# Graph attention layer over normalized node features with a scattered edge mask

A Trainium2 kernel in raw Bass, and a series of changes to it. Each change is traced through the code, then its result is given.

The kernel normalizes 384 node rows, applies ReLU, transposes the result on PE and projects it with float32 operands split into high and low parts, where ACT makes the high part, except for half of the first slab, which DVE copies, and DVE or Pool makes the low part. Weight slabs stream through three `raw` slots into a ring of split slabs. Edges become values that Pool scatters into two DRAM arrays, and these are loaded back and merged into an additive mask. Heads are then taken in pairs: PE makes scores, DVE adds the mask and takes the row extreme, ACT exponentiates, Pool normalizes, and PE transposes the probabilities and multiplies them with the values before the output projection. Each engine runs its own instruction stream, and explicit semaphores order every exchange through SBUF and the eight PSUM banks.

## The inputs

The reference program's inputs, by name, type and shape:

~~~text
x: float32 [384, 1024]
src: int32 [6528]
dst: int32 [6528]
edge_type_5: int32 [6528]
L0_gnn_edge_type_weights: float32 [4]
L0_gnn_wq: float32 [1024, 1024]
L0_gnn_bq: float32 [1024]
L0_gnn_wk: float32 [1024, 1024]
L0_gnn_bk: float32 [1024]
L0_gnn_wv: float32 [1024, 1024]
L0_gnn_bv: float32 [1024]
L0_gnn_wiq: float32 [1024, 1024]
L0_gnn_biq: float32 [1024]
L0_gnn_wik: float32 [1024, 1024]
L0_gnn_bik: float32 [1024]
L0_gnn_wiv: float32 [1024, 1024]
L0_gnn_biv: float32 [1024]
L0_gnn_wo: float32 [1024, 1024]
L0_gnn_bo: float32 [1024]
~~~

## The kernel

This version passes the check below. Parts that the changes do not touch are left out, as marked.

~~~python
from contextlib import ExitStack
import numpy as np
import concourse.bass as bass
from concourse import mybir
F32 = mybir.dt.float32
F32R = mybir.dt.float32r
F16 = mybir.dt.float16
BF16 = mybir.dt.bfloat16
I32 = mybir.dt.int32
ALU = mybir.AluOpType
ACT = mybir.ActivationFunctionType
P = 128
N = 384
F = 1024
H = 16
D = F // H
NT = N // P
KT = F // P
PAIRS = H // 2
E = 6528
ET = E // P
EG = 4
GROUPS = -(-ET // EG)
DST_ROW = 64
NW = 3 + 3 + 1
SLABS = NW * KT
HALF = 512
GS = F // HALF
KS = KT // GS
RAW = 3
RING = 4
AHEAD = RING - 1
EPS = 1e-5
LOW = -3.0e38
SCALE = 1.0 / float(np.sqrt(D))
UNWRITTEN = -1.0
assert SCALE == 0.125 and H * D == F and ET * P == E
V0, VV0, Q0, K0, QK0, O0 = 0, KT, 2 * KT, 3 * KT, 4 * KT, 6 * KT
BQ, BK, BV, BIQ, BIK, BIV = (n * KT for n in range(6))
WARM = [18, 4, 3]
TILES_AHEAD = 3
UNITS_FROM = 2
CHAIN = (NT + ET) // 2
LATE = CHAIN - NT
UNIT_ORDER = [6, 0, 7, 1, 8, 2, 9, 3, 10, 4, 11, 5, 12]
assert 2 * CHAIN == NT + ET and LATE == 6 * EG and sorted(UNIT_ORDER) == list(range(GROUPS))
LO_ALL = QK0 + TILES_AHEAD + 3
def tiles_of(group):
    return range(group * EG, min((group + 1) * EG, ET))
def gat_kernel(nc, slabs, x, edge_cols, edge_rows, edge_weights, biases, bo, out):
    with ExitStack() as ctx:
        def sb(name, shape, dt):
            return ctx.enter_context(nc.sbuf_tensor(name, shape, dt))
        def sem(name):
            return ctx.enter_context(nc.semaphore(name))
# ... lines 56 to 67 left out
        q2_lo = sb("q2_lo", [P, 2, N], F32R)
        k2_hi = sb("k2_hi", [P, 2, N], F32R)
        k2_lo = sb("k2_lo", [P, 2, N], F32R)
        work = sb("work", [P, NT * N + N], F32)
        prob = sb("prob", [P, 3, NT, N], F32)
        pt_hi = sb("pt_hi", [P, NT, N], F32R)
        pt_lo = sb("pt_lo", [P, NT, N], F32R)
        work2 = sb("work2", [P, NT * N + N], F32)
        bias = sb("bias", [P, 6 * KT], F32)
        cols_i = sb("cols_i", [P, 3, ET], I32)
        cols = sb("cols", [P, 2, ET], F32)
        rows_i = sb("rows_i", [ET, 2, P], I32)
        key_row = sb("key_row", [ET, P], F32)
        key = sb("key", [P, ET], F32)
        later = sb("later", [P, ET], F32)
        junk = sb("junk", [P, 2, P], BF16)
        key_dump = sb("key_dump", [P, ET], F32)
        live = sb("live", [P, ET], F32)
        cell = sb("cell", [P, ET], I32)
        dump = sb("dump", [P, ET], F32)
        self_cell = sb("self_cell", [P, NT], I32)
        type3 = sb("type3", [P, ET], I32)
        cls_e = sb("cls_e", [P, ET], I32)
        value = sb("value", [P, ET], F32)
        value_part = sb("value_part", [P, 2, ET], F32)
# ... lines 93 to 112 left out
                 [prob[:, 2], work2[:, 0:NT * N].rearrange("p (t n) -> p t n", n=N)]]
        mask_late = prob[:, 1]
        mask_part = prob[:, 0]
        cells = [nc.dram_tensor(f"cells{c}", (N * N + P, 1), F32) for c in range(2)]
        key_rows = nc.dram_tensor("key_rows", (1, E), F32)
        def key_copy(pos):
            first, n = [(work2, 0), (work2, 4), (work2, 8), (work, 0), (work, 4), (work, 8), (prob, 19), (prob, 23),
                        (prob, 3), (prob, 7), (prob, 11), (prob, 15), (prob, 0)][pos], len(tiles_of(UNIT_ORDER[pos])) * P
            flat = prob[:, :, :, :].rearrange("p a t n -> p (a t n)") if first[0] is prob else first[0]
            return flat[:, first[1] * P:first[1] * P + n]
        def cell_rows(c):
            return cells[c][0:N * N, :].rearrange("(t p n) a -> p t (n a)", p=P, n=N)
        bank = [ctx.enter_context(nc.psum_tensor(f"bank{i}", [P, HALF], F32)) for i in range(8)]
        h_bank = [bank[5], bank[4], bank[7], bank[6], bank[0], bank[1], bank[2], bank[5]]
        tile_bank = bank[3:5]
        v2_bank = [bank[5:8], bank[0:3]]
        pair_bank = bank[3]
        head_bank = bank[4]
        cut = HALF + HALF // 2
        out_pieces = [(0, n, slice(0, HALF), bank[b][:, :]) for n, b in enumerate((3, 2, 5))]
        out_pieces += [(1, n, slice(HALF, F), bank[b][:, :]) for n, b in enumerate((6, 0))]
        out_pieces += [(1, 2, slice(HALF, cut), bank[1][:, 0:cut - HALF]), (1, 2, slice(cut, F), bank[7][:, 0:F - cut])]
        edges_in, rows_in, small_in, y_in = sem("edges_in"), sem("rows_in"), sem("small_in"), sem("y_in")
        ew_in = sem("ew_in")
        x_in = [[sem(f"x_in{t}_{b}") for b in range(2)] for t in range(NT)]
        slab_in = [sem(f"slab_in{r}") for r in range(RAW)]
        const_step, iota_ok, above_ok = sem("const_step"), sem("iota_ok"), sem("above_ok")
        dump_ok, ident_ok, fill_ok = sem("dump_ok"), sem("ident_ok"), sem("fill_ok")
        edge_step, key_row_ok, keys_out, later_ok, value_ok = (
            sem("edge_step"), sem("key_row_ok"), sem("keys_out"), sem("later_ok"), sem("value_ok"))
        keys_in = [sem(f"keys_in{i}") for i in range(GROUPS)]
        value_step, live_ok, cell_ok = sem("value_step"), sem("live_ok"), sem("cell_ok")
        filled = sem("filled")
        scattered = [sem(f"scattered{c}") for c in range(2)]
        mask_in = sem("mask_in")
        sp_step, sp_in, sp_exp, sp_ln, sp_ok = sem("sp_step"), sem("sp_in"), sem("sp_exp"), sem("sp_ln"), sem("sp_ok")
        mask_step, mask_ok = sem("mask_step"), sem("mask_ok")
        stats_step, stats_agg, var_ok, rstd_ok, shift_ok, h_ok = (
            sem("stats_step"), sem("stats_agg"), sem("var_ok"), sem("rstd_ok"), sem("shift_ok"), sem("h_ok"))
        var_last_ok, h_step, h_last_ok = sem("var_last_ok"), sem("h_step"), sem("h_last_ok")
        h_turned, h_hi, h_lo = sem("h_turned"), sem("h_hi"), sem("h_lo")
        half_hi, half_lo, early_hi = sem("half_hi"), sem("half_lo"), sem("early_hi")
        slab_hi, slab_lo, slab_lo_dve, slab_used = sem("slab_hi"), sem("slab_lo"), sem("slab_lo_dve"), sem("slab_used")
        tile_hi, tile_lo = sem("tile_hi"), sem("tile_lo")
        v2_done, v2_hi, v2_lo = sem("v2_done"), sem("v2_hi"), sem("v2_lo")
        score_done, masked = sem("score_done"), sem("masked")
        exp_done, inv_ok, prob_ok = sem("exp_done"), sem("inv_ok"), sem("prob_ok")
        pt_done, pt_hi_ok, pt_lo_ok = sem("pt_done"), sem("pt_hi_ok"), sem("pt_lo_ok")
        head_done, half_ok, head_sum, head_hi, head_lo = (
            sem("head_done"), sem("half_ok"), sem("head_sum"), sem("head_hi"), sem("head_lo"))
        y_ok, out_done, out_ok, stored = sem("y_ok"), sem("out_done"), sem("out_ok"), sem("stored")
        def score_bank(c):
            return bank[(0, 1, 7, 2, 5, 6)[c]]
        def pt_bank(h, m):
            return bank[((0, 1, 7), (2, 5, 6))[h % 2 if h < H - 4 else 0][m]]
        block = ctx.enter_context(nc.Block())
        def tile_place(t):
            stage, j = t // KT, t % KT
            if stage < 3:
                hi, lo, b = [(b_hi, b_lo, BV), (b_hi, b_lo, BQ), (c_hi, c_lo, BK)][stage]
                return hi[:, j, :], lo[:, j, :], b + j, tile_bank[t % 2]
            pair = (t - 3 * KT) // 2
            hi, lo, b = [(q2_hi, q2_lo, BIQ), (k2_hi, k2_lo, BIK)][t % 2]
            return hi[:, pair % 2, :], lo[:, pair % 2, :], b + pair, bank[4] if t - 3 * KT in (1, 3) else pair_bank
        def split_place(s):
            j = s - O0 - KS
            if j < 0:
                return w_hi[:, s % RING, :], w_lo[:, s % RING, :]
            hi, lo = (b_hi, b_lo) if j < 3 else (c_hi, c_lo)
            part = slice(j % 3 * F, (j % 3 + 1) * F)
            return tuple(a[:, :, :].rearrange("p k n -> p (k n)")[:, part] for a in (hi, lo))
        def wait_split_place(eng, s):
            if s >= O0 + KS:
                eng.wait_ge(slab_used, O0)
            elif s >= RING:
                eng.wait_ge(slab_used, s - RING + 1)
        def lo_by_vector(s):
            return 2 <= s < LO_ALL
        def lo_count(s):
            return sum(lo_by_vector(r) == lo_by_vector(s) for r in range(s + 1))
        def wait_lo(eng, s):
            eng.wait_ge(slab_lo_dve if lo_by_vector(s) else slab_lo, lo_count(s))
        def slabs_of_step(j):
            return [range(38 + 2 * j, 39 + 2 * j), range(39 + 2 * j, 40 + 2 * j)] if j < PAIRS - 2 else [
                range(50 + 3 * (j - 6), 51 + 3 * (j - 6)), range(51 + 3 * (j - 6), 53 + 3 * (j - 6))]
        def chunk_at(j, n, x):
            return 6 * j + 2 * n + x
        def slab_of(t):
            return t if t < KT else t + KT
        def rows_of(h):
            own = (h % 2) * D
            return slice(own, own + D), slice(D - own, 2 * D - own)
# ... lines 205 to 207 left out
        def _(sp_eng):
            for t in range(NT):
                sp_eng.dma_start(x_sb[:, t, 0:HALF], x[t * P:(t + 1) * P, 0:HALF]).then_inc(x_in[t][0], 16)
            def load_keys(pos):
                unit = UNIT_ORDER[pos]
                part = key_rows[0:1, unit * EG * P:(unit * EG + len(tiles_of(unit))) * P]
                sp_eng.dma_start(key_copy(pos), part.to_broadcast([P, len(tiles_of(unit)) * P])).then_inc(
                    keys_in[pos], 16)
            for s in range(SLABS):
# ... lines 217 to 223 left out
                if s == 1:
# ... lines 225 to 227 left out
                    for i in range(2):
                        sp_eng.dma_start(rows_i[:, i, :], edge_rows[i * DST_ROW:i * DST_ROW + ET, :]).then_inc(rows_in, 16)
                    sp_eng.dma_start(cols_i[:], edge_cols).then_inc(edges_in, 16)
                if s == 2:
# ... lines 232 to 254 left out
        def _(pool):
            nc.gpsimd.iota(iota[:], pattern=[[1, N]], base=0, channel_multiplier=0,
                           allow_small_or_imprecise_dtypes=True).then_inc(iota_ok, 1)
            nc.gpsimd.memset(above[:], 1.0).then_inc(const_step, 1)
            nc.gpsimd.memset(ident[:], 0.0).then_inc(const_step, 1)
            nc.gpsimd.memset(minus_half[:], -0.5).then_inc(const_step, 1)
            nc.gpsimd.iota(dump[:], pattern=[[0, ET]], base=N * N, channel_multiplier=1,
                           allow_small_or_imprecise_dtypes=True).then_inc(dump_ok, 1)
            for t in range(NT):
                nc.gpsimd.iota(self_cell[:, t:t + 1], pattern=[[0, 1]], base=t * P * (N + 1),
                               channel_multiplier=N + 1).then_inc(dump_ok, 1)
            pool.wait_ge(const_step, 3)
            nc.gpsimd.affine_select(out=above[:], in_=above[:], compare_op=ALU.is_gt, fill=0.0,
                                    base=0, pattern=[[1, P]], channel_multiplier=-1).then_inc(above_ok, 1)
            nc.gpsimd.affine_select(out=ident[:], in_=ident[:], compare_op=ALU.not_equal, fill=1.0,
                                    base=0, pattern=[[-1, P]], channel_multiplier=1).then_inc(ident_ok, 1)
            for c in range(2):
                nc.gpsimd.memset(prob[:, c], (LOW, UNWRITTEN)[c]).then_inc(fill_ok, 1)
            for t in range(NT):
                if t < NT - 1:
                    pool.wait_ge(stats_agg, t + 1)
                    nc.gpsimd.tensor_scalar(var_eps[:, t:t + 1], mean_var[:, t, 1:2], EPS, 0.0, ALU.add,
                                            ALU.add).then_inc(var_ok, 1)
                if t < NT - 1:
                    pool.wait_ge(var_ok, t + 1)
                else:
                    pool.wait_ge(var_last_ok, 1)
                nc.gpsimd.tensor_tensor(rstd[:, t:t + 1], var_eps[:, t:t + 1], minus_half[:, 0:1],
                                        ALU.pow).then_inc(rstd_ok, 1)
                if t < NT - 1:
                    pool.wait_ge(rstd_ok, t + 1)
                    nc.gpsimd.tensor_scalar(shift[:, t:t + 1], mean_var[:, t, 0:1], rstd[:, t:t + 1], -1.0, ALU.mult,
                                            ALU.mult).then_inc(shift_ok, 1)
            def split_lo(s):
                pool.wait_ge(slab_hi, s)
                hi, lo = split_place(s)
                nc.gpsimd.tensor_tensor(lo, raw[:, s % RAW, :], hi.bitcast(F32), ALU.subtract).then_inc(slab_lo, 1)
            def pair_lo_part(pair):
                pool.wait_ge(head_hi, pair + 1)
                nc.gpsimd.tensor_tensor(a_lo[:, pair, :], head_out, a_hi[:, pair, :].bitcast(F32),
                                        ALU.subtract).then_inc(head_lo, 1)
            pool.wait_ge(h_last_ok, 2)
            for b in range(2):
                half = slice(b * HALF, (b + 1) * HALF)
                pool.wait_ge((half_hi, early_hi)[b], 1)
                nc.gpsimd.tensor_tensor(w_lo[:, 0, half], raw[:, 0, half], w_hi[:, 0, half].bitcast(F32),
                                        ALU.subtract).then_inc((half_lo, slab_lo)[b], 1)
            def scatter(i, c):
                if i == 0:
                    pool.wait_ge(filled, 32)
                    pool.wait_ge(sp_ok, 1)
                    pool.wait_ge(dump_ok, 1 + NT)
                else:
                    pool.wait_ge(scattered[c], 16 * i)
                if c == 0 and i < NT:
                    nc.gpsimd.indirect_dma_start(
                        out=cells[0][:, :], out_offset=bass.IndirectOffsetOnAxis(ap=self_cell[:, i:i + 1], axis=0),
                        in_=sp[:, 1, 3:4], in_offset=None).then_inc(scattered[0], 16)
                    return
                t = i - NT if c == 0 else LATE + i
                pool.wait_ge(value_ok, 1)
                pool.wait_ge(cell_ok, UNIT_ORDER.index(t // EG) + 1)
                nc.gpsimd.indirect_dma_start(
                    out=cells[c][:, :], out_offset=bass.IndirectOffsetOnAxis(ap=cell[:, t:t + 1], axis=0),
                    in_=value[:, t:t + 1], in_offset=None).then_inc(scattered[c], 16)
            split_lo(1)
            done = 0
# ... lines 322 to 324 left out
            for c in range(2):
                pool.wait_ge(scattered[c], 16 * CHAIN)
                pool.dma_start((mask, mask_late)[c], cell_rows(c)).then_inc(mask_in, 16)
            def norm_part(j, n):
                for x in range(2):
                    c = 2 * n + x
                    pool.wait_ge(inv_ok, chunk_at(j, n, x) + 1)
                    nc.gpsimd.tensor_scalar(probs[j % 2][x][:, n, :], probs[j % 2][x][:, n, :],
                                            row_inv[:, j % 2, c:c + 1], 1.0, ALU.mult, ALU.mult).then_inc(prob_ok, 1)
            for j in range(PAIRS):
                first, second = slabs_of_step(j)
# ... lines 336 to 345 left out
        def _(act):
            def split_hi(s):
                act.wait_ge(slab_in[s % RAW], 16 * (s // RAW + 1))
                wait_split_place(act, s)
                nc.scalar.activation(split_place(s)[0], raw[:, s % RAW, :], ACT.Copy).then_inc(slab_hi, 1)
            def tile_hi_part(t):
                hi, _, b, psum = tile_place(t)
                act.wait_ge(slab_used, slab_of(t) + 1)
                nc.scalar.activation(hi, psum[:, 0:N], ACT.Identity, bias=bias[:, b:b + 1]).then_inc(tile_hi, 1)
            def first_slab_hi():
                half = slice(0, HALF)
                act.wait_ge(slab_in[0], 16)
                nc.scalar.activation(w_hi[:, 0, half], raw[:, 0, half], ACT.Copy).then_inc(half_hi, 1)
            for t in range(NT):
                act.dma_start(x_sb[:, t, HALF:F], x[t * P:(t + 1) * P, HALF:F]).then_inc(x_in[t][1], 16)
            for t in range(NT):
                if t == NT - 1:
                    first_slab_hi()
                if t < NT - 1:
                    act.wait_ge(shift_ok, t + 1)
                    nc.scalar.activation(x_sb[:, t, :], x_sb[:, t, :], ACT.Relu, scale=rstd[:, t:t + 1],
                                         bias=shift[:, t:t + 1]).then_inc(h_ok, 1)
                else:
                    act.wait_ge(h_step, 1)
                    act.wait_ge(rstd_ok, NT)
                    part = slice(0, HALF // 2)
                    nc.scalar.activation(x_sb[:, t, part], x_sb[:, t, part], ACT.Copy,
                                         scale=rstd[:, t:t + 1]).then_inc(h_ok, 1)
            for k in range(KT):
                act.wait_ge(h_turned, k + 1)
                nc.scalar.activation(a_hi[:, k, :], h_bank[k][:, 0:N], ACT.Copy).then_inc(h_hi, 1)
                if k == KT // 2 - 1:
                    split_hi(1)
            for s in range(2, AHEAD):
                split_hi(s)
            act.wait_ge(sp_in, 1)
            nc.scalar.activation(sp[:, 2, :], sp[:, 1, :], ACT.Exp).then_inc(sp_exp, 1)
            act.wait_ge(small_in, 16)
            for s in range(QK0 + TILES_AHEAD):
                if s < 2:
                    tile_hi_part(s)
                split_hi(s + AHEAD)
                if s < VV0:
                    if s >= 2:
# ... lines 390 to 396 left out
                elif s < Q0:
                    g, k = (s - VV0) // KS, (s - VV0) % KS
                    if k == KS - 1:
                        for t in range(NT):
# ... lines 401 to 405 left out
                            nc.scalar.activation(
                                v2[:, t, g * pairs:(g + 1) * pairs, 0:4:3, :],
                                v2_bank[g][t][:, :].rearrange("p (a b d) -> p a b d", b=2, d=D),
                                ACT.Copy).then_inc(v2_hi, 1)
                else:
                    tile_hi_part(s - KT)
            def pair_hi_part(pair):
                act.wait_ge(head_sum, 2 * pair + 2)
                nc.scalar.activation(a_hi[:, pair, :], head_out, ACT.Copy).then_inc(head_hi, 1)
            def exp_part(j, n):
                for x in range(2):
                    c = 2 * n + x
                    act.wait_ge(masked, chunk_at(j, n, x) + 1)
                    nc.scalar.activation(probs[j % 2][x][:, n, :], probs[j % 2][x][:, n, :], ACT.Exp, scale=-1.0,
                                         bias=neg_max[:, j % 2, c:c + 1],
                                         accum_out=row_sum[:, j % 2, c:c + 1]).then_inc(exp_done, 1)
            def pt_hi_part(h, m):
                act.wait_ge(pt_done, h * NT + m + 1)
                nc.scalar.activation(pt_hi[:, m, :], pt_bank(h, m)[:, 0:N], ACT.Copy).then_inc(pt_hi_ok, 1)
            def half_part(h):
                own, other = rows_of(h)
                act.wait_ge(head_done, h + 1)
                b = BIV + h // 2
                nc.scalar.activation(half_sum[own, :], head_bank[other, 0:N], ACT.Identity,
                                     bias=bias[own, b:b + 1]).then_inc(half_ok, 1)
# ... lines 431 to 461 left out
        def _(dve):
            def edge_keys():
                dve.wait_ge(edges_in, 16)
                nc.vector.tensor_copy(cols[:], cols_i[:, 0:2, :]).then_inc(edge_step, 1)
                nc.vector.tensor_scalar(type3[:], cols_i[:, 2, :], 3, None, ALU.add).then_inc(edge_step, 1)
                dve.wait_ge(edge_step, 2)
                nc.vector.scalar_tensor_tensor(key[:], cols[:, 0, :], float(N), cols[:, 1, :],
                                               op0=ALU.mult, op1=ALU.add).then_inc(edge_step, 1)
                nc.vector.tensor_scalar(cls_e[:], type3[:], 3, None, ALU.bitwise_and).then_inc(edge_step, 1)
                dve.wait_ge(dump_ok, 1)
                dve.wait_ge(edge_step, 4)
                nc.vector.tensor_tensor(key_dump[:], key[:], dump[:], ALU.subtract).then_inc(edge_step, 1)
            def edge_sign():
                dve.wait_ge(ew_in, 16)
                nc.vector.tensor_scalar(sp[:, 0, :], ew[:], -1.0, None, ALU.mult).then_inc(sp_step, 1)
                nc.vector.tensor_scalar(sp[:, 4, :], ew[:], 0.0, None, ALU.max).then_inc(sp_step, 1)
                dve.wait_ge(sp_step, 1)
                nc.vector.tensor_tensor(sp[:, 1, :], sp[:, 0, :], ew[:], ALU.min).then_inc(sp_in, 1)
            def edge_unit_later(pos):
                tiles = tiles_of(UNIT_ORDER[pos])
                dve.wait_ge(keys_in[pos], 16)
                dve.wait_ge(above_ok, 1)
                for i, t in enumerate(tiles):
                    turn = pos * EG + i
                    if turn >= 2:
                        dve.wait_ge(later_ok, turn - 1)
                    nc.vector.scalar_tensor_tensor(
                        junk[:, turn % 2, :], key_copy(pos)[:, i * P:(i + 1) * P], key[:, t:t + 1], above[:],
                        op0=ALU.is_equal, op1=ALU.mult, accum_out=later[:, t:t + 1]).then_inc(later_ok, 1)
            def edge_unit_cells(pos):
                tiles = tiles_of(UNIT_ORDER[pos])
                a, b = tiles[0], tiles[-1] + 1
                dve.wait_ge(later_ok, min(pos * EG + EG, ET))
                nc.vector.scalar_tensor_tensor(live[:, a:b], later[:, a:b], 0.0, key_dump[:, a:b],
                                               op0=ALU.is_equal, op1=ALU.mult).then_inc(live_ok, 1)
                dve.wait_ge(live_ok, pos + 1)
                nc.vector.tensor_tensor(cell[:, a:b], live[:, a:b], dump[:, a:b], ALU.add).then_inc(cell_ok, 1)
            def edge_unit(pos):
                edge_unit_later(pos)
                edge_unit_cells(pos)
            def edge_values():
                dve.wait_ge(sp_ln, 1)
                dve.wait_ge(sp_step, 2)
                nc.vector.tensor_tensor(sp[:, 0, :], sp[:, 3, :], sp[:, 4, :], ALU.add).then_inc(sp_step, 1)
                dve.wait_ge(sp_step, 3)
                nc.vector.tensor_scalar(sp[:, 1, :], sp[:, 0, :], 1.0 / SCALE, None, ALU.mult).then_inc(sp_ok, 1)
                dve.wait_ge(sp_ok, 1)
                nc.vector.tensor_scalar(value_part[:, 0, :], cls_e[:], 0.0, sp[:, 1, 0:1], ALU.is_equal,
                                        ALU.mult).then_inc(value_step, 1)
                for c in range(1, 4):
                    last, into = value_part[:, (c - 1) % 2, :], value if c == 3 else value_part[:, c % 2, :]
                    dve.wait_ge(value_step, 2 * c - 1)
                    nc.vector.tensor_scalar(live[:], cls_e[:], float(c), sp[:, 1, c:c + 1], ALU.is_equal,
                                            ALU.mult).then_inc(value_step, 1)
                    dve.wait_ge(value_step, 2 * c)
                    nc.vector.tensor_tensor(into[:, :], live[:], last, ALU.add).then_inc(
                        value_step if c < 3 else value_ok, 1)
                dve.wait_ge(value_ok, 1)
            for t in range(NT):
                for b in range(2):
                    dve.wait_ge(x_in[t][b], 16)
                    nc.vector.bn_stats(stats[:, t, b, :], x_sb[:, t, b * HALF:(b + 1) * HALF]).then_inc(stats_step, 1)
                dve.wait_ge(stats_step, 2 * (t + 1))
                nc.vector.bn_aggr(mean_var[:, t, :], stats[:, t, :, :]).then_inc(stats_agg, 1)
                if t == NT - 1:
                    dve.wait_ge(stats_agg, NT)
                    nc.vector.tensor_scalar(var_eps[:, t:t + 1], mean_var[:, t, 1:2], EPS, None, ALU.add).then_inc(var_last_ok, 1)
            for b in range(2):
                h_last = x_sb[:, NT - 1, b * HALF:(b + 1) * HALF]
                nc.vector.tensor_scalar(h_last, h_last, mean_var[:, NT - 1, 0:1], 0.0, ALU.subtract,
                                        ALU.max).then_inc(h_step, 1)
            dve.wait_ge(rstd_ok, NT)
            dve.wait_ge(h_step, 2)
            for part in (slice(HALF // 2, HALF), slice(HALF, F)):
                h_last = x_sb[:, NT - 1, part]
                nc.vector.tensor_scalar(h_last, h_last, rstd[:, NT - 1:NT], None, ALU.mult).then_inc(h_last_ok, 1)
            def tile_lo_part(t):
                hi, lo, b, psum = tile_place(t)
                dve.wait_ge(tile_hi, t + 1)
                nc.vector.scalar_tensor_tensor(lo, psum[:, 0:N], bias[:, b:b + 1], hi.bitcast(F32),
                                               op0=ALU.add, op1=ALU.subtract).then_inc(tile_lo, 1)
            def pair_lo_part(pair):
                dve.wait_ge(head_hi, pair + 1)
                nc.vector.tensor_tensor(a_lo[:, pair, :], head_out, a_hi[:, pair, :].bitcast(F32),
                                        ALU.subtract).then_inc(head_lo, 1)
            def split_lo(s):
                dve.wait_ge(slab_hi, s)
                hi, lo = split_place(s)
                nc.vector.tensor_tensor(lo, raw[:, s % RAW, :], hi.bitcast(F32), ALU.subtract).then_inc(slab_lo_dve, 1)
            def build_mask():
                dve.wait_ge(mask_in, 32)
                nc.vector.scalar_tensor_tensor(mask_part, mask_late, 0.0, mask, op0=ALU.is_lt,
                                               op1=ALU.mult).then_inc(mask_step, 1)
                dve.wait_ge(mask_step, 1)
                nc.vector.scalar_tensor_tensor(mask, mask_late, 0.0, mask_part, op0=ALU.max,
                                               op1=ALU.add).then_inc(mask_ok, 1)
            for k in range(KT):
                dve.wait_ge(h_hi, k + 1)
                nc.vector.tensor_tensor(a_lo[:, k, :], h_bank[k][:, 0:N], a_hi[:, k, :].bitcast(F32),
                                        ALU.subtract).then_inc(h_lo, 1)
                if k == 0:
                    dve.wait_ge(slab_in[0], 16)
                    nc.vector.tensor_copy(w_hi[:, 0, HALF:F], raw[:, 0, HALF:F]).then_inc(early_hi, 1)
                if k == KT // 2:
                    dve.wait_ge(rows_in, 32)
                    nc.vector.scalar_tensor_tensor(key_row[:], rows_i[:, 0, :], float(N), rows_i[:, 1, :],
                                                   op0=ALU.mult, op1=ALU.add).then_inc(key_row_ok, 1)
            edge_sign()
            for s in range(2, AHEAD):
                split_lo(s)
            for s in range(QK0 + TILES_AHEAD):
# ... lines 573 to 599 left out
            def max_part(j, n):
                for x in range(2):
                    c, at = 2 * n + x, chunk_at(j, n, x)
                    dve.wait_ge(score_done, at + 1)
                    if at == 0:
                        dve.wait_ge(mask_ok, 1)
                    if at == 6:
                        dve.wait_ge(y_ok, NT)
                    nc.vector.tensor_tensor_reduce(
                        out=probs[j % 2][x][:, n, :], in0=score_bank(c)[:, 0:N], in1=mask[:, n, :], scale=-SCALE,
                        scalar=3.4e38, op0=ALU.add, op1=ALU.min,
                        accum_out=neg_max[:, j % 2, c:c + 1]).then_inc(masked, 1)
            def inv_part(j, n):
                for x in range(2):
                    c = 2 * n + x
                    dve.wait_ge(exp_done, chunk_at(j, n, x) + 1)
                    nc.vector.reciprocal(row_inv[:, j % 2, c:c + 1], row_sum[:, j % 2, c:c + 1]).then_inc(inv_ok, 1)
            def pt_lo_part(h, m):
                dve.wait_ge(pt_hi_ok, h * NT + m + 1)
                nc.vector.tensor_tensor(pt_lo[:, m, :], pt_bank(h, m)[:, 0:N], pt_hi[:, m, :].bitcast(F32),
                                        ALU.subtract).then_inc(pt_lo_ok, 1)
            def head_part(h):
                own, _ = rows_of(h)
                dve.wait_ge(half_ok, h + 1)
                if h >= 2:
                    dve.wait_ge(head_lo, h // 2)
                nc.vector.tensor_tensor(head_out[own, :], head_bank[own, 0:N], half_sum[own, :],
                                        ALU.add).then_inc(head_sum, 1)
            def y_part(t):
                dve.wait_ge(y_in, 16 * (NT + 1))
                nc.vector.tensor_tensor(y[:, t, :], y[:, t, :], bo_sb, ALU.add).then_inc(y_ok, 1)
# ... lines 631 to 666 left out
            for i, (_, n, cols_out, psum) in enumerate(out_pieces):
                dve.wait_ge(out_done, i + 1)
                nc.vector.tensor_tensor(y[:, n, cols_out], psum, y[:, n, cols_out], ALU.add).then_inc(out_ok, 1)
        @block.tensor
        def _(pe):
            def products(psum, w, a, first, last):
                nc.tensor.matmul(psum, w[0], a[0], start=first, stop=False)
                nc.tensor.matmul(psum, w[1], a[0], start=False, stop=False)
                return nc.tensor.matmul(psum, w[0], a[1], start=False, stop=last)
            def split_slab(s):
                wait_lo(pe, s)
                return split_place(s)
            def tile(t, a_h, a_l, ks=range(KT)):
# ... lines 680 to 689 left out
                if k == KT - 1:
                    mm.then_inc(slab_used, 1)
            def moving(s, base, a_h, a_l, banks, done):
                hi, lo = split_slab(s)
                g, part = (s - base) // KS, (s - base) % KS
                for n in range(NT):
                    m = slice(n * P, (n + 1) * P)
                    for b in range(GS):
                        k, c = part * GS + b, slice(b * HALF, (b + 1) * HALF)
                        mm = products(banks[g][n][:, :], (a_h[:, k, m], a_l[:, k, m]), (hi[:, c], lo[:, c]),
                                      k == 0, k == KT - 1)
                    if n == NT - 1:
                        mm.then_inc(slab_used, 1)
                    elif part == KS - 1:
                        mm.then_inc(done, 1)
            def warm(n):
                for _ in range(n):
                    nc.tensor.matmul(tile_bank[0][:, 0:N], above[:], iota[:], start=True, stop=True)
            def turn_h(k, t):
                mm = nc.tensor.transpose(h_bank[k][:, t * P:(t + 1) * P], x_sb[:, t, k * P:(k + 1) * P], ident[:])
                if t == NT - 1:
                    mm.then_inc(h_turned, 1)
            pe.wait_ge(iota_ok, 1)
            pe.wait_ge(above_ok, 1)
            warm(WARM[0])
            pe.wait_ge(ident_ok, 1)
            for t in range(NT - 1):
                pe.wait_ge(h_ok, t + 1)
                for k in range(KT - 1):
                    turn_h(k, t)
                warm(WARM[t + 1])
            pe.wait_ge(h_ok, NT)
            for k in range(2):
                turn_h(k, NT - 1)
            pe.wait_ge(h_last_ok, 1)
            for k in range(2, KT // 2):
                turn_h(k, NT - 1)
            def first_tile():
                hi, lo = split_place(0)
                psum = tile_place(0)[3][:, 0:N]
                def product(w, a, k, last=False):
                    return nc.tensor.matmul(psum, w[:, k * P:(k + 1) * P], a[:, k, :], start=(k == 0 and w is hi and a is a_hi),
                                            stop=last)
                for k in range(KT):
                    if k == KT // 2:
                        wait_lo(pe, 0)
                    pe.wait_ge(h_hi, k + 1)
                    product(hi, a_hi, k)
                    if k >= 2:
                        product(lo, a_hi, k)
                    if k == 0:
                        pe.wait_ge(h_last_ok, 2)
                        for late in range(KT // 2, KT - 1):
                            turn_h(late, NT - 1)
                    pe.wait_ge(h_lo, k + 1)
                    mm = product(hi, a_lo, k, k == KT - 1)
                    if k == 0:
                        for t in range(NT):
                            turn_h(KT - 1, t)
                    if k == 1:
                        pe.wait_ge(half_lo, 1)
                        for early in range(2):
                            product(lo, a_hi, early)
                mm.then_inc(slab_used, 1)
            first_tile()
            for t in range(KT):
                if t >= 1:
                    tile(t, a_hi, a_lo)
            for s in range(VV0, Q0):
                if s - VV0 < KS:
                    pe.wait_ge(tile_lo, (s - VV0 + 1) * GS)
# ... lines 761 to 763 left out
            def pair_tile(t, ks=range(KT)):
                if t % 2 == 0:
                    tile(t, b_hi, b_lo, ks)
                else:
                    tile(t, c_hi, c_lo, ks)
            def scores(j, n):
# ... lines 770 to 774 left out
                for p, (q, k) in enumerate(((q2_hi, k2_hi), (q2_hi, k2_lo), (q2_lo, k2_hi))):
                    for x in range(2):
# ... lines 777 to 779 left out
                        if p == 2:
                            mm.then_inc(score_done, 1)
            def turn_probs(h):
                pe.wait_ge(prob_ok, chunk_at(h // 2, NT - 1, h % 2) + 1)
                j, turn = h // 2 + 1, h % 2 if h < H - 4 else 0
                for m in range(NT):
                    if j < PAIRS:
                        pe.wait_ge(masked, chunk_at(j, (turn * NT + m) // 2, (turn * NT + m) % 2) + 1)
                    for n in range(NT):
                        mm = nc.tensor.transpose(pt_bank(h, m)[:, n * P:(n + 1) * P],
                                                 probs[h // 2 % 2][h % 2][:, n, m * P:(m + 1) * P], ident[:])
                    mm.then_inc(pt_done, 1)
            def heads_values(h):
                pair = h // 2
                if h >= 1:
                    pe.wait_ge(head_sum, h)
                else:
                    pe.wait_ge(tile_lo, 3 * KT + 4)
                for m in range(NT):
                    pe.wait_ge(pt_lo_ok, h * NT + m + 1)
                    w = v2[:, m, pair, 2 * (h % 2):2 * (h % 2) + 2, :]
                    nc.tensor.matmul(head_bank[:, 0:N], w, pt_hi[:, m, :], start=(m == 0), stop=False)
                    mm = nc.tensor.matmul(head_bank[:, 0:N], w, pt_lo[:, m, :], start=False, stop=(m == NT - 1))
                mm.then_inc(head_done, 1)
            def out_part(piece, ks):
                g, n, cols_out, psum = out_pieces[piece]
# ... lines 806 to 870 left out
def kernel(x, src, dst, edge_type_5, L0_gnn_edge_type_weights, L0_gnn_wq, L0_gnn_bq, L0_gnn_wk, L0_gnn_bk,
# ... lines 872 to 875 left out
    def stay(w):
        return np.asarray(w).reshape(KT, P, KT, P).transpose(0, 3, 2, 1).reshape(KT, P, F)
    def move(w):
        return np.asarray(w).reshape(GS, HALF, KS, GS, P).transpose(0, 2, 4, 3, 1).reshape(KT, P, F)
# ... lines 880 to 894 left out
    args = [nc.dram_tensor(name, a.shape, mybir.dt.from_np(a.dtype), kind="ExternalInput").ap()
            for name, a in arrays.items()]
    out = nc.dram_tensor("out_y", (N, F), F32, kind="ExternalOutput").ap()
# ... lines 898 to 900 left out
~~~

## The check

Each version is built for the chip and then run in the instruction-level simulator with its race detector on. The run must end, and the outputs must be finite and agree with the reference within bounds. A version can fail by a data race (a PSUM bank conflict among them), a semaphore race, a deadlock, NaN or inf, wrong values, a read of memory that it has not written, or a refusal by the build. The simulator fills memory that was never written with NaN and refuses most reads of bytes that still belong to an earlier tile.

## Change 1, to the kernel above

~~~diff
--- before.py
+++ after.py
@@ -122,8 +122,11 @@
             return flat[:, first[1] * P:first[1] * P + n]
         def cell_rows(c):
             return cells[c][0:N * N, :].rearrange("(t p n) a -> p t (n a)", p=P, n=N)
-        bank = [ctx.enter_context(nc.psum_tensor(f"bank{i}", [P, HALF], F32)) for i in range(8)]
-        h_bank = [bank[5], bank[4], bank[7], bank[6], bank[0], bank[1], bank[2], bank[5]]
+        bank_low = ctx.enter_context(nc.psum_tensor("bank_low", [P, NT, HALF], F32))
+        bank = [bank_low[:, i, :] for i in range(NT)]
+        bank += [ctx.enter_context(nc.psum_tensor(f"bank{i}", [P, HALF], F32)) for i in range(NT, 8)]
+        slack = slice(N, HALF)
+        h_bank = [bank[5], bank[4], bank[7], bank[6], bank[0], bank[1], bank[2]]
         tile_bank = bank[3:5]
         v2_bank = [bank[5:8], bank[0:3]]
         pair_bank = bank[3]
@@ -166,6 +169,10 @@
         def pt_bank(h, m):
             return bank[((0, 1, 7), (2, 5, 6))[h % 2 if h < H - 4 else 0][m]]
         block = ctx.enter_context(nc.Block())
+        def turned_h(k):
+            return h_bank[k][:, 0:N] if k < KT - 1 else bank_low[:, :, slack]
+        def h_columns(a, k):
+            return a[:, k, :] if k < KT - 1 else a[:, k, :].rearrange("p (t n) -> p t n", n=P)
         def tile_place(t):
             stage, j = t // KT, t % KT
             if stage < 3:
@@ -373,7 +380,7 @@
                                          scale=rstd[:, t:t + 1]).then_inc(h_ok, 1)
             for k in range(KT):
                 act.wait_ge(h_turned, k + 1)
-                nc.scalar.activation(a_hi[:, k, :], h_bank[k][:, 0:N], ACT.Copy).then_inc(h_hi, 1)
+                nc.scalar.activation(h_columns(a_hi, k), turned_h(k), ACT.Copy).then_inc(h_hi, 1)
                 if k == KT // 2 - 1:
                     split_hi(1)
             for s in range(2, AHEAD):
@@ -557,7 +564,7 @@
                                                op1=ALU.add).then_inc(mask_ok, 1)
             for k in range(KT):
                 dve.wait_ge(h_hi, k + 1)
-                nc.vector.tensor_tensor(a_lo[:, k, :], h_bank[k][:, 0:N], a_hi[:, k, :].bitcast(F32),
+                nc.vector.tensor_tensor(h_columns(a_lo, k), turned_h(k), h_columns(a_hi, k).bitcast(F32),
                                         ALU.subtract).then_inc(h_lo, 1)
                 if k == 0:
                     dve.wait_ge(slab_in[0], 16)
@@ -706,7 +713,8 @@
                 for _ in range(n):
                     nc.tensor.matmul(tile_bank[0][:, 0:N], above[:], iota[:], start=True, stop=True)
             def turn_h(k, t):
-                mm = nc.tensor.transpose(h_bank[k][:, t * P:(t + 1) * P], x_sb[:, t, k * P:(k + 1) * P], ident[:])
+                place = h_bank[k][:, t * P:(t + 1) * P] if k < KT - 1 else bank[t][:, slack]
+                mm = nc.tensor.transpose(place, x_sb[:, t, k * P:(k + 1) * P], ident[:])
                 if t == NT - 1:
                     mm.then_inc(h_turned, 1)
             pe.wait_ge(iota_ok, 1)
@@ -715,7 +723,7 @@
             pe.wait_ge(ident_ok, 1)
             for t in range(NT - 1):
                 pe.wait_ge(h_ok, t + 1)
-                for k in range(KT - 1):
+                for k in range(KT):
                     turn_h(k, t)
                 warm(WARM[t + 1])
             pe.wait_ge(h_ok, NT)
@@ -739,13 +747,10 @@
                         product(lo, a_hi, k)
                     if k == 0:
                         pe.wait_ge(h_last_ok, 2)
-                        for late in range(KT // 2, KT - 1):
+                        for late in range(KT // 2, KT):
                             turn_h(late, NT - 1)
                     pe.wait_ge(h_lo, k + 1)
                     mm = product(hi, a_lo, k, k == KT - 1)
-                    if k == 0:
-                        for t in range(NT):
-                            turn_h(KT - 1, t)
                     if k == 1:
                         pe.wait_ge(half_lo, 1)
                         for early in range(2):
~~~

The last transposed block of h moves from `bank[5]` to the `slack` columns of banks 0 to 2, now one tensor `bank_low`, and its transposes are issued with the others. Two things are to be checked: whether PE, ACT and DVE accesses to the banks of `bank_low` are kept apart wherever they must be, and whether `turned_h` and `h_columns` pair every column with its place in `a_hi` and `a_lo`.

`h_bank[6]` is `bank[2]`, so ACT's copy at `k == 6` reads columns 0 to 383 of that bank once `act.wait_ge(h_turned, k + 1)` sees 7. `turn_h` increments `h_turned` once per block, at `t == NT - 1`. Blocks 0 to 3 bring it to 4, and `for late in range(KT // 2, KT):` issues the last transposes of blocks 4 to 7. Block 6 makes it 7; block 7 follows directly and writes `bank[2][:, slack]`, columns 384 to 511.

Count 7 releases ACT without covering block 7, so an ACT read and a PE write share bank 2 unordered. The Trainium skill's PSUM page forbids two engines on one bank and quadrant at once, disjoint columns included. A second fault comes later in ACT's order: its copy at `k == 7` reads banks 0 to 2 with no wait on `h_lo`, while DVE may still read `h_bank[4]` to `h_bank[6]`.

The columns pair correctly. `bank[t][:, slack]` holds columns 128t to 128t + 127 of the block, and `"p (t n) -> p t n"` addresses the same ones. The version has a data race.

Verdict: it fails with a data race.

Result: the version failed with a data race.

~~~text
PsumBankConflict: PSUM bank conflict (core 0): Activation READ(bank_low) and the earlier PE WRITE(bank_low) both use PSUM bank 2, partitions 0-31, and nothing orders them: the earlier instruction is PE instruction #50 and engine Activation is only synchronized with PE instructions through #49. Two engines may not access one 2048-byte PSUM bank within the same 32-partition quadrant at the same time, reads included and whether or not their bytes overlap (here partitions 0-127 on PE and 0-127 on Activation): the bank is one single-ported RAM per partition and the hardware does not arbitrate. On trn2 the NEFF runs to completion and NRT reports TRAINIUM_NC_ERROR_TYPE_PSUM_COLLISION (NRT_EXEC_COMPLETED_WITH_ERR, code 1004), a colliding read can return corrupted data and a colliding Activation or DVE write is mostly dropped; measured for every pairing of a PE write, an Activation read or write and a DVE read or write in one block, clean across quadrants and across banks. Order the two with a semaphore wait, or put them on different banks. (neuron-cc's scheduler fences such pairs, in a pass concourse does not run; Tile serializes the accesses to each PSUM bank.)
[cut]
~~~

## Change 2, to the kernel above

~~~diff
--- before.py
+++ after.py
@@ -122,8 +122,11 @@
             return flat[:, first[1] * P:first[1] * P + n]
         def cell_rows(c):
             return cells[c][0:N * N, :].rearrange("(t p n) a -> p t (n a)", p=P, n=N)
-        bank = [ctx.enter_context(nc.psum_tensor(f"bank{i}", [P, HALF], F32)) for i in range(8)]
-        h_bank = [bank[5], bank[4], bank[7], bank[6], bank[0], bank[1], bank[2], bank[5]]
+        bank_low = ctx.enter_context(nc.psum_tensor("bank_low", [P, NT, HALF], F32))
+        bank = [bank_low[:, i, :] for i in range(NT)]
+        bank += [ctx.enter_context(nc.psum_tensor(f"bank{i}", [P, HALF], F32)) for i in range(NT, 8)]
+        slack = slice(N, HALF)
+        h_bank = [bank[5], bank[4], bank[7], bank[6], bank[0], bank[1], bank[2]]
         tile_bank = bank[3:5]
         v2_bank = [bank[5:8], bank[0:3]]
         pair_bank = bank[3]
@@ -149,7 +152,7 @@
         mask_step, mask_ok = sem("mask_step"), sem("mask_ok")
         stats_step, stats_agg, var_ok, rstd_ok, shift_ok, h_ok = (
             sem("stats_step"), sem("stats_agg"), sem("var_ok"), sem("rstd_ok"), sem("shift_ok"), sem("h_ok"))
-        var_last_ok, h_step, h_last_ok = sem("var_last_ok"), sem("h_step"), sem("h_last_ok")
+        h_step, h_last_ok = sem("h_step"), sem("h_last_ok")
         h_turned, h_hi, h_lo = sem("h_turned"), sem("h_hi"), sem("h_lo")
         half_hi, half_lo, early_hi = sem("half_hi"), sem("half_lo"), sem("early_hi")
         slab_hi, slab_lo, slab_lo_dve, slab_used = sem("slab_hi"), sem("slab_lo"), sem("slab_lo_dve"), sem("slab_used")
@@ -166,6 +169,10 @@
         def pt_bank(h, m):
             return bank[((0, 1, 7), (2, 5, 6))[h % 2 if h < H - 4 else 0][m]]
         block = ctx.enter_context(nc.Block())
+        def turned_h(k):
+            return h_bank[k][:, 0:N] if k < KT - 1 else bank_low[:, :, slack]
+        def h_columns(a, k):
+            return a[:, k, :] if k < KT - 1 else a[:, k, :].rearrange("p (t n) -> p t n", n=P)
         def tile_place(t):
             stage, j = t // KT, t % KT
             if stage < 3:
@@ -275,10 +282,7 @@
                     pool.wait_ge(stats_agg, t + 1)
                     nc.gpsimd.tensor_scalar(var_eps[:, t:t + 1], mean_var[:, t, 1:2], EPS, 0.0, ALU.add,
                                             ALU.add).then_inc(var_ok, 1)
-                if t < NT - 1:
-                    pool.wait_ge(var_ok, t + 1)
-                else:
-                    pool.wait_ge(var_last_ok, 1)
+                pool.wait_ge(var_ok, t + 1)
                 nc.gpsimd.tensor_tensor(rstd[:, t:t + 1], var_eps[:, t:t + 1], minus_half[:, 0:1],
                                         ALU.pow).then_inc(rstd_ok, 1)
                 if t < NT - 1:
@@ -373,7 +377,7 @@
                                          scale=rstd[:, t:t + 1]).then_inc(h_ok, 1)
             for k in range(KT):
                 act.wait_ge(h_turned, k + 1)
-                nc.scalar.activation(a_hi[:, k, :], h_bank[k][:, 0:N], ACT.Copy).then_inc(h_hi, 1)
+                nc.scalar.activation(h_columns(a_hi, k), turned_h(k), ACT.Copy).then_inc(h_hi, 1)
                 if k == KT // 2 - 1:
                     split_hi(1)
             for s in range(2, AHEAD):
@@ -525,7 +529,7 @@
                 nc.vector.bn_aggr(mean_var[:, t, :], stats[:, t, :, :]).then_inc(stats_agg, 1)
                 if t == NT - 1:
                     dve.wait_ge(stats_agg, NT)
-                    nc.vector.tensor_scalar(var_eps[:, t:t + 1], mean_var[:, t, 1:2], EPS, None, ALU.add).then_inc(var_last_ok, 1)
+                    nc.vector.tensor_scalar(var_eps[:, t:t + 1], mean_var[:, t, 1:2], EPS, None, ALU.add).then_inc(var_ok, 1)
             for b in range(2):
                 h_last = x_sb[:, NT - 1, b * HALF:(b + 1) * HALF]
                 nc.vector.tensor_scalar(h_last, h_last, mean_var[:, NT - 1, 0:1], 0.0, ALU.subtract,
@@ -557,7 +561,7 @@
                                                op1=ALU.add).then_inc(mask_ok, 1)
             for k in range(KT):
                 dve.wait_ge(h_hi, k + 1)
-                nc.vector.tensor_tensor(a_lo[:, k, :], h_bank[k][:, 0:N], a_hi[:, k, :].bitcast(F32),
+                nc.vector.tensor_tensor(h_columns(a_lo, k), turned_h(k), h_columns(a_hi, k).bitcast(F32),
                                         ALU.subtract).then_inc(h_lo, 1)
                 if k == 0:
                     dve.wait_ge(slab_in[0], 16)
@@ -706,7 +710,8 @@
                 for _ in range(n):
                     nc.tensor.matmul(tile_bank[0][:, 0:N], above[:], iota[:], start=True, stop=True)
             def turn_h(k, t):
-                mm = nc.tensor.transpose(h_bank[k][:, t * P:(t + 1) * P], x_sb[:, t, k * P:(k + 1) * P], ident[:])
+                place = h_bank[k][:, t * P:(t + 1) * P] if k < KT - 1 else bank[t][:, slack]
+                mm = nc.tensor.transpose(place, x_sb[:, t, k * P:(k + 1) * P], ident[:])
                 if t == NT - 1:
                     mm.then_inc(h_turned, 1)
             pe.wait_ge(iota_ok, 1)
@@ -715,7 +720,7 @@
             pe.wait_ge(ident_ok, 1)
             for t in range(NT - 1):
                 pe.wait_ge(h_ok, t + 1)
-                for k in range(KT - 1):
+                for k in range(KT):
                     turn_h(k, t)
                 warm(WARM[t + 1])
             pe.wait_ge(h_ok, NT)
@@ -739,13 +744,10 @@
                         product(lo, a_hi, k)
                     if k == 0:
                         pe.wait_ge(h_last_ok, 2)
-                        for late in range(KT // 2, KT - 1):
+                        for late in range(KT // 2, KT):
                             turn_h(late, NT - 1)
                     pe.wait_ge(h_lo, k + 1)
                     mm = product(hi, a_lo, k, k == KT - 1)
-                    if k == 0:
-                        for t in range(NT):
-                            turn_h(KT - 1, t)
                     if k == 1:
                         pe.wait_ge(half_lo, 1)
                         for early in range(2):
~~~

The last transposed block of h moves into the `slack` columns of `bank_low`, and DVE's last `var_eps` write now increments `var_ok` in place of `var_last_ok`. Two things are to be checked: whether each `var_ok` count that Pool waits for implies that column `t` of `var_eps` is written, and whether PE, ACT and DVE accesses to the banks of `bank_low` are kept apart wherever they must be.

`var_ok` receives three increments: two from Pool, after its writes to columns 0 and 1 of `var_eps`, and one from DVE, after its write to column 2. Pool waits for 1, 2 and 3 through `pool.wait_ge(var_ok, t + 1)`. DVE's write waits for `stats_agg` at 3, which DVE's own `bn_aggr` raises, and the rest of that loop waits only for `x_in` and `stats_step`.

Nothing therefore holds DVE's increment behind Pool's waits. If DVE finishes its three trips while Pool's write of column 0 is outstanding, the wait for 1 passes on column 2. The wait for 2 can pass on columns 0 and 2. Only the wait for 3 needs all three writes, so the version has a semaphore race.

The banks hold a second fault. At `h_turned` 7 ACT reads `h_bank[6]`, which is `bank[2]`, while PE's next transpose writes `bank[2][:, slack]`. It is met later: PE gets there past `pe.wait_ge(h_ok, NT)`, which needs `rstd_ok` at 3 and hence `var_ok` at 3.

Verdict: it fails with a semaphore race.

Result: the version failed with a semaphore race.

~~~text
SemaphoreRace: DVE (I-1273) increments semaphore 154:var_ok from 2 to 3 and is not ordered after Pool (I-233)'s wait for it >= 1, which can be met by Pool (I-231) (incremented it to 1) and also by this update: on hardware the wait may pass after either.
~~~

## Change 3, to the kernel above

~~~diff
--- before.py
+++ after.py
@@ -374,7 +374,7 @@
             for k in range(KT):
                 act.wait_ge(h_turned, k + 1)
                 nc.scalar.activation(a_hi[:, k, :], h_bank[k][:, 0:N], ACT.Copy).then_inc(h_hi, 1)
-                if k == KT // 2 - 1:
+                if k == KT // 2:
                     split_hi(1)
             for s in range(2, AHEAD):
                 split_hi(s)
~~~

ACT now issues `split_hi(1)` one iteration later in its `a_hi` loop, after the copy for `k == KT // 2`. Two things are to be checked: whether ACT, PE, Pool and DVE still advance without a cycle of waits through `h_turned`, `h_hi` and `slab_hi`, and whether each `slab_hi` count still stands for the same slab where `split_lo` and the reuse of `raw` rely on it.

ACT's copy at `k == 4` waits for `h_turned` at 5. PE reaches 4 before `first_tile()`, and count 5 comes from `turn_h(late, NT - 1)`, behind `h_hi` at 1 and `pe.wait_ge(h_last_ok, 2)`. ACT's copy of block 0 gives the first. DVE gives the second before its `a_lo` loop, once `rstd_ok` is 3, which Pool raises ahead of `split_lo(1)`. In `first_tile`, `half_lo` and `wait_lo(pe, 0)` need only Pool's two half-slab subtractions, which also precede `split_lo(1)`. None of these stands behind `slab_hi`, so delaying its first increment by one copy closes no cycle.

`split_hi(1)` still precedes `for s in range(2, AHEAD):`, whose one trip is slab 2, and the Trainium skill's TensorE page calls ACT's queue strict FIFO. Increment 1 remains slab 1 and increment 2 slab 2. Pool's `split_lo(1)` waits for 1 and DVE's `split_lo(2)` for 2, so each reads a finished `w_hi` slot. As the sequence is unchanged, a count that guards a `raw` slot names the same slab.

Verdict: it passes the check.

Result: the version passed the check.
